# A change to a kernel

A Trainium2 kernel in raw Bass for eight cores. Each change is traced through the code before it is run; then its result is given, and at the end why.

## The inputs

From the reference program:

~~~python
kernel_name = 'mk_conv_preact_d4_conv_nhwc256_r4_4f69e1'
~~~

The reference program's inputs, by name, type and shape, before any split over the cores:

~~~text
x: float32 [2, 64, 64, 64]
L0_conv_kernel: float32 [3, 3, 2, 32, 64]
L0_conv_bias: float32 [64]
L1_conv_W: float32 [64, 64]
L2_conv_W: float32 [64, 64]
L3_conv_W_in: float32 [256, 64]
L3_conv_conv_w: float32 [128, 1, 4]
L3_conv_conv_b: float32 [128]
L3_conv_W_out: float32 [64, 128]
~~~

## The kernel

This version passes the check below. Parts that the changes do not touch are left out, as marked.

~~~python
from contextlib import ExitStack
import concourse.bass as bass
from concourse import mybir
F32 = mybir.dt.float32
F16 = mybir.dt.float16
U32 = mybir.dt.uint32
ALU = mybir.AluOpType
ACT = mybir.ActivationFunctionType
CORES = 8
B, IMG, C = 2, 64, 64
SHARES = CORES // B
T = IMG * IMG
HALVES = 2
HC = HALVES * C
HT = T // HALVES
HROWS = IMG // HALVES
QT = T // SHARES
SEAMS = SHARES
CTX = C // 2
LAYERS = 2
BANK = 512
CHUNKS = HT // BANK
TILES = T // 128
HTILES = HT // 128
DI = 128
TAPS = 4
GN_EPS = 1e-5
SIM_EPS = 1e-12
XN_SCALE = 256.0
P_SCALE = 2.0 ** 14
RELU_SCALE = P_SCALE ** 0.5 / XN_SCALE ** 2
T_SCALE = 16.0
EXPONENT = 0x7F800000
STEP_TILES = 4
GROUPS = T // BANK
PCOLS = STEP_TILES * BANK
COLUMNS = 2
def blocks_in_order():
    order = []
    for g in range(0, GROUPS, COLUMNS):
        own = range(g, g + COLUMNS)
        inner = [(a, q) for a in own for q in own if q <= a]
        if g:
            inner.sort(key=lambda block: block[0] == block[1])
        order += inner + [(a, q) for a in range(g + COLUMNS, GROUPS) for q in own]
    return order
BLOCKS = blocks_in_order()
STEPS = len(BLOCKS)
TURNED = [step for step, (a, g) in enumerate(BLOCKS) if a != g]
AHEAD = 2
TURN_LAG = 2
R_SLOTS, P_SLOTS, H_SLOTS, TURN_SLOTS = 2, 3, 3, 4
PAIRS = (0, 2)
Y_BANKS, Z_BANKS = (4, 5), (6, 7)
PARTIALS = [(g, a) for g in range(0, GROUPS, COLUMNS) for a in range(g + COLUMNS, GROUPS)]
def is_turned(step):
    return 0 <= step < STEPS and BLOCKS[step][0] != BLOCKS[step][1]
def turned_before(step):
    return sum(k < step for k in TURNED)
def partial_of(step):
    a, g = BLOCKS[step]
    first = g - g % COLUMNS
    return PARTIALS.index((first, a)) if a >= first + COLUMNS else None
def sum_order():
    order = []
    for step in range(STEPS + TURN_LAG):
        if is_turned(step - TURN_LAG):
            a, g = BLOCKS[step - TURN_LAG]
            n = partial_of(step - TURN_LAG)
            order.append(("turned", step - TURN_LAG, ("y", a) if n is None else ("z", n)))
        if step < STEPS:
            order.append(("direct", step, ("y", BLOCKS[step][1])))
    return order
SUMS = sum_order()
FIRST_SUM = {to: (kind, step) for kind, step, to in reversed(SUMS)}
LAST_SUM = {to: (kind, step) for kind, step, to in SUMS}
def emptied_after(to):
    kind, step = LAST_SUM[to]
    return min(step + (TURN_LAG if kind == "turned" else 0) + 1, STEPS - 1)
CROSSED = 2
NORMED = (slice(0, BANK), slice(BANK, 2 * BANK), slice(2 * BANK, HT))
SPREAD_BANKS = (4, 5)
VBATCH = 4
VALUE_BATCHES = HTILES // VBATCH
ROWS = BANK // IMG
LEAD = TAPS
STRIP_ROWS = HROWS + 2
TAP_ROWS = {0: 0, 2: CTX, 1: 2 * CTX}
CENTRE_ROW = 3 * CTX
NORM_PACK = 4
LAST_ROW = (HTILES // NORM_PACK - 1) * HALVES
CONST_WIDTHS = (128, HC, 128, LAST_ROW + 32, SEAMS)
START_WARM = 13
WARM_PRODUCTS = ((0, 11), (10, 3), (6, 8), (10, 12))
OWN = 4
PIECE = QT // OWN
def half_of(h):
    return slice(h * C, (h + 1) * C)
def chunk(n):
    return slice(n * BANK, (n + 1) * BANK)
def own_piece(n):
    return slice(n * PIECE, (n + 1) * PIECE)
def strip_part(n):
    return 0 if n == 0 else n * ROWS + 2, (n + 1) * ROWS + 2
STRIP_INNER = slice(1, IMG - 1)
STRIP_EDGES = (
    (slice(TAP_ROWS[0], TAP_ROWS[0] + CTX), slice(IMG - 1, IMG)),
    (slice(TAP_ROWS[2], TAP_ROWS[2] + CTX), slice(0, 1)),
    (slice(TAP_ROWS[1], CENTRE_ROW + CTX), slice(0, IMG, IMG - 1)),
)
class Chain:
    def __init__(self, eng, sem):
        self.eng, self.sem, self.n = eng, sem, 0
    def link(self, ins):
        self.n += 1
        ins.then_inc(self.sem, 1)
        self.eng.wait_ge(self.sem, self.n)
def build(nc, x, x_strips, constants, conv_k, conv_b, w1, w2, w_in, dw_w, dw_b, w_out, out):
    with ExitStack() as ctx:
        def sb(name, shape, dt=F32):
            return ctx.enter_context(nc.sbuf_tensor(name, shape, dt))
        def sem(name):
            return ctx.enter_context(nc.semaphore(name))
        X = sb("X", [HC, HT])
        Xn = sb("Xn", [HC, HT])
        Hn, Hsq = sb("Hn", [HC, HT]), sb("Hsq", [HC, HT])
        XS = sb("XS", [128, T], F16)
        XR = sb("XR", [128, T], F16)
        TS = sb("TS", [128, HALVES, HTILES, 2 * C], F16)
        consts = sb("consts", [128, sum(CONST_WIDTHS)])
        starts = [sum(CONST_WIDTHS[:i]) for i in range(len(CONST_WIDTHS))]
        ident, quad_mean, strip_mean, tile_rows, mask = (
            consts[:, a:a + n] for a, n in zip(starts, CONST_WIDTHS))
        ones = sb("ones", [128, 128])
        conv_w = sb("conv_w", [128, 3, C])
        conv_seam = sb("conv_seam", [128, 2, SEAMS, C])
        conv_bias = sb("conv_bias", [HC, 1])
        w_diag = sb("w_diag", [HC, LAYERS, HC])
        w_sq = sb("w_sq", [HC, LAYERS, HC])
        w_pow = sb("w_pow", [HC, LAYERS, HC])
        w_scaled = sb("w_scaled", [HC, LAYERS, HC])
        y_unscale = sb("y_unscale", [HC, LAYERS])
        w_in_nat = sb("w_in_nat", [DI, 2, C])
        w_out_nat = sb("w_out_nat", [C, DI])
        dw = sb("dw", [DI, TAPS])
        dw_bias = sb("dw_bias", [DI, 1])
        w_taps_nat = sb("w_taps_nat", [DI, TAPS, C])
        w_taps = sb("w_taps", [128, 2, DI])
        gate_abs = sb("gate_abs", [DI, C])
        gate_max = sb("gate_max", [DI, 1])
        gate_pow = sb("gate_pow", [DI, 1])
        gate_inv = sb("gate_inv", [DI, 1])
        gate_unscale = sb("gate_unscale", [DI, 1])
        gate_nat = sb("gate_nat", [DI, C])
        gate_t = sb("gate_t", [C, DI])
        gate_hi = sb("gate_hi", [2 * C, DI], F16)
        gate_lo = sb("gate_lo", [2 * C, DI], F16)
        w_outT = sb("w_outT", [DI, C])
        bn = sb("bn", [HC, CHUNKS, 6])
        mv = sb("mv", [HC, 2])
        gmean = sb("gmean", [HC, 1])
        dev2 = sb("dev2", [HC, 1])
        eps, unread = sb("eps", [HC, 1]), sb("unread", [HC, 1])
        gvar = sb("gvar", [HC, 1])
        gstd = sb("gstd", [HC, 1])
        rstd0 = sb("rstd0", [HC, 1])
        newton = sb("newton", [HC, 1])
        rhalf = sb("rhalf", [HC, 1])
        mhalf = sb("mhalf", [HC, 1])
        rstd = sb("rstd", [HC, 1])
        nshift = sb("nshift", [HC, 1])
        row_of = sb("row_of", [128, HTILES, HC])
        n2, nrm, nrt, inv = (sb(n, [128, 128]) for n in ("n2", "nrm", "nrt", "inv"))
        TW = sb("TW", [128, HALVES, HTILES, C])
        Rr = [sb(f"R{i}", [128, PCOLS])[:] for i in range(R_SLOTS)]
        Th = [sb(f"Th{i}", [128, PCOLS], F16)[:] for i in range(TURN_SLOTS)]
        Tl = [sb(f"Tl{i}", [128, PCOLS], F16)[:] for i in range(TURN_SLOTS)]
        Pp = [sb(f"P{i}", [128, PCOLS])[:] for i in range(P_SLOTS)]
        Ph = [sb(f"Ph{i}", [128, PCOLS], F16)[:] for i in range(H_SLOTS)]
        Pl = [sb(f"Pl{i}", [128, PCOLS], F16)[:] for i in range(H_SLOTS)]
        strips = sb("strips", [128, HALVES, STRIP_ROWS, IMG])
        strip = [strips[:, h] for h in range(HALVES)]
        seq = sb("seq", [2 * C, LEAD + QT])
        before = sb("before", [HC, TAPS - 1])
        Hs = sb("Hs", [2 * C, QT], F16)
        Su = [Xn[:, own_piece(n)] for n in range(OWN)]
        Sz = [Xn[:, own_piece(OWN + n)] for n in range(OWN)]
        Yg = [Hsq[:, own_piece(n)] for n in range(OWN)]
        PS = ctx.enter_context(nc.psum_tensor("PS", [128, 8, BANK], F32))
        def value_sums(v):
            return PS[:, v, :].rearrange("p (k h d) -> p h k d", h=HALVES, d=C)
        consts_loaded, conv_w_loaded, sim_w_loaded, ssm_w_loaded = (
            sem(n) for n in ("consts_loaded", "conv_w_loaded", "sim_w_loaded", "ssm_w_loaded"))
        x_loaded = [sem(f"x_loaded{n}") for n in range(CHUNKS)]
        strip_loaded = [sem(f"strip_loaded{n}") for n in range(CHUNKS)]
        row_of_zeroed, rows_of_ready = sem("row_of_zeroed"), sem("rows_of_ready")
        ones_ready, zeros_ready, seam_w_ready = sem("ones_ready"), sem("zeros_ready"), sem("seam_w_ready")
        dve_step, epi_step = sem("dve_step"), sem("epi_step")
        wsq_ready, wnorm_ready, wstd_in, wstd_ready, wscaled_ready = (
            sem(n) for n in ("wsq_ready", "wnorm_ready", "wstd_in", "wstd_ready", "wscaled_ready"))
        wgate_ready, gate_lo_ready = sem("wgate_ready"), sem("gate_lo_ready")
        wtaps_ready, wtapsT_ready, w_last_ready = sem("wtaps_ready"), sem("wtapsT_ready"), sem("w_last_ready")
        stats_ready, gmean_ready, dev2_ready, gvar_ready, std_ready, norm_ready = (
            sem(n) for n in ("stats_ready", "gmean_ready", "dev2_ready", "gvar_ready", "std_ready", "norm_ready"))
        strip_dve_ready, strip_act_ready, conv_ready, x_updated = (
            sem(n) for n in ("strip_dve_ready", "strip_act_ready", "conv_ready", "x_updated"))
        h_ready, hsq_ready, hsq_last_ready, n2_ready, n2max_ready, nrm_ready, inv_ready = (
            sem(n) for n in ("h_ready", "hsq_ready", "hsq_last_ready", "n2_ready", "n2max_ready", "nrm_ready", "inv_ready"))
        bc_ready, xn_ready = sem("bc_ready"), sem("xn_ready")
# ... lines 210 to 213 left out
        t_ready, thi_ready, tlo_ready = sem("t_ready"), sem("thi_ready"), sem("tlo_ready")
        s_ready, relu_done, sq_done, ph_done, pl_ready, pv_done, turned_used, x_added, y_used, z_used, tw_ready = (
            sem(n) for n in ("s_ready", "relu_done", "sq_done", "ph_done", "pl_ready", "pv_done", "turned_used", "x_added",
                             "y_used", "z_used", "tw_ready"))
        turned = [sem(f"turned{i}") for i in range(TURN_SLOTS)]
        def nth_turned(layer, step):
            return layer * len(TURNED) + turned_before(step)
        def wait_turned(eng, n):
            eng.wait_ge(turned[n % TURN_SLOTS], 32 * (n // TURN_SLOTS + 1))
        def wait_weights_used(eng, layer, step):
            if is_turned(step):
                eng.wait_ge(pl_ready, nth_turned(layer, step) + 1)
            else:
                eng.wait_ge(pv_done, layer * STEPS + step + 1)
        def wait_summed(eng, layer, to):
            kind, step = LAST_SUM[to]
            if kind == "turned":
                eng.wait_ge(turned_used, nth_turned(layer, step) + 1)
            else:
                eng.wait_ge(pv_done, layer * STEPS + step + 1)
        before_normed, before_ready, seq_first_ready, seq_second_ready, h_hi_ready, h_lo_ready = (
            sem(n) for n in ("before_normed", "before_ready", "seq_first_ready", "seq_second_ready", "h_hi_ready",
# ... lines 236 to 238 left out
        ZEROS = 5
        CONV_LOADS = 7
        block = ctx.enter_context(nc.Block())
        @block.sync
        def _(sp):
# ... lines 244 to 268 left out
            for layer in range(LAYERS):
# ... lines 270 to 275 left out
                for step in TURNED:
                    n = nth_turned(layer, step)
                    slot = n % TURN_SLOTS
                    if n >= TURN_SLOTS:
                        sp.wait_ge(turned_used, n - TURN_SLOTS + 1)
                    for part_ready, part, to in ((ph_done, Ph, Th), (pl_ready, Pl, Tl)):
                        sp.wait_ge(part_ready, n + 1)
                        sp.dma_start_transpose(to[slot].rearrange("p (k r) -> p k r", r=128),
                                               part[n % H_SLOTS]).then_inc(turned[slot], 16)
            for n in range(OWN):
                sp.wait_ge(x_final, n + 1)
# ... lines 287 to 327 left out
        def _(act):
            def group_std(done):
                act.wait_ge(gmean_ready, done)
                nc.scalar.activation(dev2[:], PS[:, 6, 0:1], ACT.Square, bias=mv[:, 0:1], scale=-1.0).then_inc(dev2_ready, 1)
                act.wait_ge(gvar_ready, done)
                nc.scalar.activation(gstd[:], PS[:, 4, 0:1], ACT.Sqrt, bias=eps[:]).then_inc(std_ready, 1)
# ... lines 334 to 344 left out
            for layer in range(LAYERS):
# ... lines 346 to 369 left out
                def relu(step):
                    at = layer * STEPS + step
                    if at >= R_SLOTS:
                        act.wait_ge(sq_done, at - R_SLOTS + 1)
                    for e in range(2):
                        bank = PAIRS[(at * 2 + e) % len(PAIRS)]
                        act.wait_ge(s_ready, at * 2 + e + 1)
                        nc.scalar.activation(Rr[at % R_SLOTS][:, e * 2 * BANK:(e + 1) * 2 * BANK],
                                             PS[:, bank:bank + 2, :].rearrange("p z n -> p (z n)"),
                                             ACT.Relu, scale=RELU_SCALE).then_inc(relu_done, 1)
                def square(step):
                    at = layer * STEPS + step
                    act.wait_ge(relu_done, at * 2 + 2)
                    if at >= P_SLOTS:
                        wait_weights_used(act, *divmod(at - P_SLOTS, STEPS))
                    nc.scalar.activation(Pp[at % P_SLOTS], Rr[at % R_SLOTS], ACT.Square).then_inc(sq_done, 1)
                relu(0)
                for step in range(STEPS):
                    if step + 1 < STEPS:
                        relu(step + 1)
                    square(step)
# ... lines 391 to 403 left out
        def _(dve):
# ... lines 405 to 414 left out
            def group_norm(done, mean_column=0):
                nc.vector.bn_aggr(mv[:], bn[:].rearrange("p n s -> p (n s)")).then_inc(stats_ready, 1)
                dve.wait_ge(dev2_ready, done)
                nc.vector.tensor_copy(gmean[:], PS[:, 6, mean_column:mean_column + 1])
                dve.wait_ge(std_ready, done)
                nc.vector.reciprocal(rstd0[:], gstd[:])
                link(nc.vector.tensor_scalar(gvar[:], PS[:, 4, 0:1], GN_EPS, None, ALU.add))
                nc.vector.scalar_tensor_tensor(out=newton[:], in0=rstd0[:], scalar=rstd0[:, 0:1], in1=gvar[:],
                                               op0=ALU.mult, op1=ALU.mult)
                nc.vector.tensor_scalar(rhalf[:], rstd0[:], -0.5, None, ALU.mult)
                link(nc.vector.scalar_tensor_tensor(out=mhalf[:], in0=gmean[:], scalar=0.5, in1=rstd0[:],
                                                    op0=ALU.mult, op1=ALU.mult))
                nc.vector.scalar_tensor_tensor(out=rstd[:], in0=newton[:], scalar=-3.0, in1=rhalf[:],
                                               op0=ALU.add, op1=ALU.mult)
                nc.vector.scalar_tensor_tensor(out=nshift[:], in0=newton[:], scalar=-3.0, in1=mhalf[:],
                                               op0=ALU.add, op1=ALU.mult).then_inc(norm_ready, 1)
            def normalised(out_, in_, rows):
                return nc.vector.tensor_scalar(out_, in_, gmean[rows, 0:1], rstd[rows, 0:1], ALU.subtract, ALU.mult)
            group_norm(1, mean_column=1)
            dve.wait_ge(norm_ready, 1)
# ... lines 435 to 443 left out
            def scale_value_weights():
                flat = "p l n -> p (l n)"
                dve.wait_ge(wnorm_ready, 1)
                nc.vector.tensor_scalar(w_pow[:].rearrange(flat), PS[:, 4, 0:LAYERS * HC], 1e-30, None,
                                        ALU.max).then_inc(wstd_in, 1)
                dve.wait_ge(wstd_ready, 1)
                bits = w_pow[:].rearrange(flat).bitcast(U32)
                link(nc.vector.tensor_scalar(bits, bits, EXPONENT, None, ALU.bitwise_and))
                mirrored = w_sq[:].rearrange(flat).bitcast(U32)
                link(nc.vector.tensor_scalar(mirrored, bits, EXPONENT, None, ALU.bitwise_xor))
                nc.vector.scalar_tensor_tensor(out=w_scaled[:], in0=w_diag[:], scalar=T_SCALE / 2, in1=w_sq[:],
                                               op0=ALU.mult, op1=ALU.mult).then_inc(wscaled_ready, 1)
            def output_scales():
                dve.wait_ge(wscaled_ready, 1)
                for l in range(LAYERS):
                    ins = nc.vector.scalar_tensor_tensor(out=w_sq[:, l, :], in0=w_pow[:, l, :],
                                                         scalar=1.0 / (T_SCALE * P_SCALE), in1=ident,
                                                         op0=ALU.mult, op1=ALU.mult)
                link(ins)
                link(nc.vector.tensor_reduce(out=y_unscale[:], in_=w_sq[:], axis=mybir.AxisListType.X, op=ALU.add))
            def last_weights():
                dve.wait_ge(ssm_w_loaded, 16 * 4)
                for i in range(TAPS):
                    ins = nc.vector.tensor_scalar(w_taps_nat[:, i, :], w_in_nat[:, 0, :], dw[:, TAPS - 1 - i:TAPS - i], None,
                                                  ALU.mult)
                ins.then_inc(wtaps_ready, 1)
                gate = w_in_nat[:, 1, :]
                link(nc.vector.scalar_tensor_tensor(out=gate_abs[:], in0=gate, scalar=-1.0, in1=gate, op0=ALU.mult,
                                                    op1=ALU.max))
                link(nc.vector.tensor_reduce(out=gate_max[:], in_=gate_abs[:], axis=mybir.AxisListType.X, op=ALU.max))
                link(nc.vector.tensor_scalar(gate_pow[:], gate_max[:], 1e-30, None, ALU.max))
                bits = gate_pow[:].bitcast(U32)
                link(nc.vector.tensor_scalar(bits, bits, EXPONENT, None, ALU.bitwise_and))
                link(nc.vector.reciprocal(gate_inv[:], gate_pow[:]))
                nc.vector.tensor_scalar(gate_unscale[:], gate_pow[:], 1.0 / (T_SCALE * XN_SCALE), None, ALU.mult)
                nc.vector.tensor_scalar(gate_nat[:], gate, gate_inv[:, 0:1], T_SCALE, ALU.mult, ALU.mult).then_inc(
                    wgate_ready, 1)
            def split_gate():
                dve.wait_ge(w_last_ready, 1)
                for half in (half_of(0), half_of(1)):
                    nc.vector.tensor_tensor(gate_lo[half, :], gate_t[:], gate_hi[0:C, :], ALU.subtract).then_inc(
                        gate_lo_ready, 1)
            dve.wait_ge(conv_w_loaded, 16 * CONV_LOADS)
            for n in range(CHUNKS):
                dve.wait_ge(conv_ready, n + 1)
                nc.vector.scalar_tensor_tensor(out=X[:, chunk(n)], in0=PS[:, n, :], scalar=conv_bias[:, 0:1],
                                               in1=X[:, chunk(n)], op0=ALU.add, op1=ALU.add).then_inc(x_updated, 1)
                dve.wait_ge(x_updated, n + 1)
                ins = nc.vector.bn_stats(bn[:, n, :], X[:, chunk(n)])
                if n == 0:
                    scale_value_weights()
            link(ins)
            added = 0
            for layer in range(LAYERS):
                group_norm(layer + 2)
                dve.wait_ge(norm_ready, layer + 2)
                for cols in NORMED:
                    normalised(Hn[:, cols], X[:, cols], slice(0, HC)).then_inc(h_ready, 1)
                dve.wait_ge(h_ready, (layer + 1) * len(NORMED))
                last = chunk(CHUNKS - 1)
                nc.vector.tensor_tensor(Hsq[:, last], Hn[:, last], Hn[:, last], ALU.mult).then_inc(hsq_last_ready, 1)
                dve.wait_ge(n2_ready, layer + 1)
                nc.vector.tensor_scalar(n2[:], PS[:, 7, 0:128], SIM_EPS, None, ALU.max).then_inc(n2max_ready, 1)
                dve.wait_ge(nrm_ready, layer + 1)
                link(nc.vector.reciprocal(nrm[:], nrm[:]))
                link(nc.vector.scalar_tensor_tensor(out=nrt[:], in0=nrm[:], scalar=-0.5 * XN_SCALE, in1=nrm[:],
                                                    op0=ALU.mult, op1=ALU.mult))
                link(nc.vector.tensor_tensor(nrt[:], nrt[:], n2[:], ALU.mult))
                nc.vector.scalar_tensor_tensor(out=inv[:], in0=nrt[:], scalar=1.5 * XN_SCALE, in1=nrm[:],
                                               op0=ALU.add, op1=ALU.mult).then_inc(inv_ready, 1)
                def value_parts(half):
                    dve.wait_ge(tw_ready, (layer + 1) * VALUE_BATCHES)
                    nc.vector.tensor_copy(TS[:, half, :, 0:C], TW[:, half]).then_inc(thi_ready, 1)
                    dve.wait_ge(thi_ready, layer * HALVES + half + 1)
                    nc.vector.tensor_tensor(TS[:, half, :, C:2 * C], TW[:, half], TS[:, half, :, 0:C],
                                            ALU.subtract).then_inc(tlo_ready, 1)
                def unit_vectors(i):
                    dve.wait_ge(bc_ready, layer * CHUNKS + i + 1)
                    cols = chunk(i)
                    nc.vector.tensor_tensor(Xn[:, cols], PS[:, SPREAD_BANKS[i % 2], :], Hn[:, cols], ALU.mult).then_inc(
                        xn_ready, 1)
                def unit_vectors_lo(i):
                    rows, cols = half_of(0), chunk(i)
                    dve.wait_ge(hi_ready[0], layer * CHUNKS + i + 1)
                    nc.vector.tensor_tensor(XR[rows, cols], Xn[rows, cols], XS[rows, cols], ALU.subtract).then_inc(
                        lo_ready[0], 1)
                    dve.wait_ge(lo_ready[0], layer * CHUNKS + i + 1)
                    nc.vector.tensor_copy(XS[C:HC, cols], XR[rows, cols]).then_inc(lo_crossed, 1)
                for i in range(CROSSED):
                    unit_vectors(i)
                for i in range(CROSSED):
                    unit_vectors_lo(i)
                for i in range(CROSSED, CHUNKS):
                    unit_vectors(i)
                    rows, cols = half_of(0), chunk(i)
                    dve.wait_ge(xn_ready, layer * CHUNKS + i + 1)
                    nc.vector.tensor_copy(XS[rows, cols], Xn[rows, cols]).then_inc(hi_ready[0], 1)
                    dve.wait_ge(hi_ready[0], layer * CHUNKS + i + 1)
                    nc.vector.tensor_copy(XR[C:HC, cols], XS[rows, cols])
                    unit_vectors_lo(i)
                def part_hi(step):
                    at, n = layer * STEPS + step, nth_turned(layer, step)
                    dve.wait_ge(sq_done, at + 1)
                    if n >= H_SLOTS:
                        before_layer, before_n = divmod(n - H_SLOTS, len(TURNED))
                        dve.wait_ge(pv_done, before_layer * STEPS + TURNED[before_n] + 1)
                        wait_turned(dve, n - H_SLOTS)
                    nc.vector.tensor_copy(Ph[n % H_SLOTS], Pp[at % P_SLOTS]).then_inc(ph_done, 1)
                def part_lo(step):
                    at, n = layer * STEPS + step, nth_turned(layer, step)
                    dve.wait_ge(ph_done, n + 1)
                    nc.vector.tensor_tensor(Pl[n % H_SLOTS], Pp[at % P_SLOTS], Ph[n % H_SLOTS],
                                            ALU.subtract).then_inc(pl_ready, 1)
                def add_to_image(group, bank, freed, part):
                    nonlocal added
                    rows, cols = half_of(group // CHUNKS), chunk(group % CHUNKS)
                    dve.wait_ge(x_added, added)
                    ins = nc.vector.scalar_tensor_tensor(
                        out=X[rows, cols], in0=PS[part * C:(part + 1) * C, bank, :],
                        scalar=y_unscale[rows, layer:layer + 1], in1=X[rows, cols], op0=ALU.mult, op1=ALU.add)
                    ins.then_inc(x_added, 1)
                    added += 1
                    if part:
                        dve.wait_ge(x_added, added)
                        dve.sem_inc(freed, 1)
                def add_sums(group):
                    wait_summed(dve, layer, ("y", group))
                    for part in range(2):
                        add_to_image(group, Y_BANKS[group % len(Y_BANKS)], y_used, part)
                def add_partial(n):
                    wait_summed(dve, layer, ("z", n))
                    for part in range(2):
                        add_to_image(PARTIALS[n][1], Z_BANKS[n % len(Z_BANKS)], z_used, part)
                def statistics(n):
                    return nc.vector.bn_stats(bn[:, n, :], X[:, chunk(n)])
                for step in range(STEPS):
                    if is_turned(step):
                        part_hi(step)
                        part_lo(step)
                    if step == 0:
                        value_parts(0)
                    if step == 4:
                        value_parts(1)
                    if (layer, step) == (0, 6):
                        output_scales()
                    if (layer, step) == (0, 16):
                        last_weights()
                    if (layer, step) == (1, 6):
                        split_gate()
                    for n in range(len(PARTIALS)):
                        if emptied_after(("z", n)) == step:
                            add_partial(n)
                    for group in range(GROUPS):
                        if emptied_after(("y", group)) == step:
                            add_sums(group)
                            if group >= CHUNKS:
                                dve.wait_ge(x_added, added)
                                ins = statistics(group - CHUNKS)
                link(ins)
            group_norm(LAYERS + 2)
            dve.wait_ge(norm_ready, LAYERS + 2)
            own = half_of(0)
            for n in range(OWN):
                at = LEAD - 1 + n * PIECE
                normalised(seq[0:C, at:at + PIECE], X[own, own_piece(n)], own).then_inc(seq_first_ready, 1)
            for n in range(OWN):
                tokens = seq[0:C, LEAD - 1 + n * PIECE:LEAD - 1 + (n + 1) * PIECE]
                dve.wait_ge(seq_first_ready, n + 1)
                nc.vector.tensor_scalar(Hs[0:C, own_piece(n)], tokens, XN_SCALE, None, ALU.mult).then_inc(h_hi_ready, 1)
                dve.wait_ge(h_hi_ready, n + 1)
                nc.vector.scalar_tensor_tensor(out=Hs[C:2 * C, own_piece(n)], in0=tokens, scalar=XN_SCALE,
                                               in1=Hs[0:C, own_piece(n)], op0=ALU.mult, op1=ALU.subtract).then_inc(
                    h_lo_ready, 1)
            def into_image(n):
                dve.wait_ge(o_ready, n + 1)
                nc.vector.tensor_tensor(X[own, own_piece(n)], PS[0:C, 4 + n, 0:PIECE], X[own, own_piece(n)],
                                        ALU.add).then_inc(x_final, 1)
            for n in range(OWN):
                dve.wait_ge(silu_done, n + 1)
                nc.vector.scalar_tensor_tensor(out=Yg[n], in0=Su[n], scalar=4.0, in1=Sz[n],
                                               op0=ALU.mult, op1=ALU.mult).then_inc(gated_ready, 1)
                if n >= 1:
                    into_image(n - 1)
            into_image(OWN - 1)
        @block.tensor
        def _(pe):
            mm = nc.tensor.matmul
            def keep_warm(products):
                for _ in range(products):
                    mm(PS[:, 7, 0:128], ones[:], ones[:], start=True, stop=True)
            def group_means(done, means=quad_mean):
                keep_warm(WARM_PRODUCTS[done - 1][0])
                pe.wait_ge(stats_ready, done)
                ins = mm(PS[:, 6, 0:1], quad_mean, mv[:, 0:1], start=True, stop=True)
                if means is not quad_mean:
                    ins = mm(PS[:, 6, 1:2], means, mv[:, 0:1], start=True, stop=True)
                ins.then_inc(gmean_ready, 1)
                mm(PS[:, 4, 0:1], means, mv[:, 1:2], start=True, stop=False)
                pe.wait_ge(dev2_ready, done)
                mm(PS[:, 4, 0:1], means, dev2[:], start=False, stop=True).then_inc(gvar_ready, 1)
                keep_warm(WARM_PRODUCTS[done - 1][1])
            pe.wait_ge(ones_ready, 1)
            keep_warm(START_WARM)
            pe.wait_ge(consts_loaded, 16)
            group_means(1, strip_mean)
            pe.wait_ge(conv_w_loaded, 16 * CONV_LOADS)
            pe.wait_ge(zeros_ready, ZEROS)
            for n in range(CHUNKS):
                pe.wait_ge(strip_dve_ready, n + 1)
                pe.wait_ge(strip_act_ready, n + 1)
                seam_above = n % 2 == 0
                seam_ky, full_ky = (0, 2) if seam_above else (2, 0)
                beside = slice(0, IMG) if seam_above else slice(BANK - IMG, BANK)
                rest = slice(IMG, BANK) if seam_above else slice(0, BANK - IMG)
                def operand(h, ky, cols):
                    first = n * ROWS + ky + cols.start // IMG
                    return strip[h][:, first:first + (cols.stop - cols.start) // IMG, :].rearrange("p r w -> p (r w)")
                for h in range(HALVES):
                    mm(PS[half_of(h), n, :], conv_w[:, 1, :], operand(h, 1, slice(0, BANK)), start=True, stop=False)
                for h in range(HALVES):
                    mm(PS[half_of(h), n, rest], conv_w[:, seam_ky, :], operand(h, seam_ky, rest), start=False, stop=False)
                pe.wait_ge(seam_w_ready, 2 * SEAMS)
                for h in range(HALVES):
                    seam = (h * CHUNKS + n + 1) // 2 % SEAMS
                    mm(PS[half_of(h), n, beside], conv_seam[:, 0 if seam_above else 1, seam, :],
                       operand(h, seam_ky, beside), start=False, stop=False)
                for h in range(HALVES):
                    ins = mm(PS[half_of(h), n, :], conv_w[:, full_ky, :], operand(h, full_ky, slice(0, BANK)), start=False,
                             stop=True)
                ins.then_inc(conv_ready, 1)
                if n == 0:
                    pe.wait_ge(wsq_ready, 1)
                    mm(PS[:, 4, 0:LAYERS * HC], ones[:], w_sq[:].rearrange("p l n -> p (l n)"), start=True,
                       stop=True).then_inc(wnorm_ready, 1)
            def transpose_last_weights():
                pe.wait_ge(wtaps_ready, 1)
                for s in range(2):
                    nc.tensor.transpose(PS[:, 3, s * DI:(s + 1) * DI],
                                        w_taps_nat[:, 2 * s:2 * s + 2, :].rearrange("d t c -> d (t c)"), ident)
                pe.wait_ge(wgate_ready, 1)
                nc.tensor.transpose(PS[0:C, 3, 2 * DI:3 * DI], gate_nat[:], ident)
                nc.tensor.transpose(PS[:, 3, 3 * DI:3 * DI + C], w_out_nat[:], ident[0:C, 0:C]).then_inc(
                    wtapsT_ready, 1)
            for layer in range(LAYERS):
                if layer == 1:
                    transpose_last_weights()
                group_means(layer + 2)
                def values(v):
                    for i in range(VBATCH):
                        k = v * VBATCH + i
                        ins = mm(PS[:, v, i * HC:(i + 1) * HC],
                                 Hn[:, k * 128:(k + 1) * 128], w_scaled[:, layer, :], start=True, stop=True)
                    ins.then_inc(t_ready, 1)
                def spread(i):
                    if i >= 2:
                        pe.wait_ge(xn_ready, layer * CHUNKS + i - 1)
                    for k in range(STEP_TILES):
                        ins = mm(PS[:, SPREAD_BANKS[i % 2], k * 128:(k + 1) * 128], row_of[:, i * STEP_TILES + k, :], inv[:],
                                 start=True, stop=True)
                    ins.then_inc(bc_ready, 1)
                if layer == 0:
                    pe.wait_ge(rows_of_ready, HTILES // NORM_PACK)
                if layer == 0:
                    pe.wait_ge(wscaled_ready, 1)
                pe.wait_ge(h_ready, layer * len(NORMED) + 1)
                values(0)
                for n in range(CHUNKS):
                    if n < CHUNKS - 1:
                        pe.wait_ge(hsq_ready, layer * (CHUNKS - 1) + n + 1)
                    else:
                        pe.wait_ge(hsq_last_ready, layer + 1)
                    for k in range(n * HTILES // CHUNKS, (n + 1) * HTILES // CHUNKS):
                        at = LAST_ROW - k // NORM_PACK * HALVES
                        rows = slice(k % NORM_PACK * 32, (k % NORM_PACK + 1) * 32)
                        ins = mm(PS[rows, 7, 0:128], tile_rows[:, at:at + 32], Hsq[:, k * 128:(k + 1) * 128],
                                 start=(k < NORM_PACK), stop=(k >= HTILES - NORM_PACK))
                ins.then_inc(n2_ready, 1)
                pe.wait_ge(h_ready, (layer + 1) * len(NORMED))
                for v in range(1, VALUE_BATCHES):
                    if layer == 1 and v == VALUE_BATCHES - 1:
                        pe.wait_ge(w_last_ready, 1)
                    values(v)
                pe.wait_ge(inv_ready, layer + 1)
                for i in range(CHUNKS):
                    spread(i)
                def similarities(step):
                    a, g = BLOCKS[step]
                    queries, at = chunk(g), layer * STEPS + step
                    if a >= CHUNKS:
                        pe.wait_ge(moved1[a - CHUNKS], (layer + 1) * 32)
                    else:
                        if a < CROSSED:
                            pe.wait_ge(hi_crossed, layer * CROSSED + a + 1)
                        pe.wait_ge(lo_crossed, layer * CHUNKS + a + 1)
                    for jj in range(STEP_TILES):
                        pair = at * 2 + jj // 2
                        bank = PAIRS[pair % len(PAIRS)] + jj % 2
                        if jj % 2 == 0 and step * 2 + jj // 2 >= len(PAIRS):
                            pe.wait_ge(relu_done, pair - len(PAIRS) + 1)
                        if step == 0:
                            pe.wait_ge(tw_ready, layer * VALUE_BATCHES + jj + 1)
# ... lines 745 to 748 left out
                        if jj % 2 == 1:
                            ins.then_inc(s_ready, 1)
                def values_of(group, tile):
                    return divmod(group * STEP_TILES + tile, HTILES)
                def wait_bank(kind, step, to):
                    if FIRST_SUM[to] != (kind, step):
                        return
                    if to[0] == "z":
                        n = layer * len(PARTIALS) + to[1]
                        if n >= len(Z_BANKS):
                            pe.wait_ge(z_used, n - len(Z_BANKS) + 1)
                    else:
                        n = layer * GROUPS + to[1]
                        if n >= len(Y_BANKS):
                            pe.wait_ge(y_used, n - len(Y_BANKS) + 1)
                def weighted_sums(step):
                    a, g = BLOCKS[step]
                    n, to = nth_turned(layer, step), ("y", g)
                    pe.wait_ge(pl_ready, n + 1)
                    pe.wait_ge(tlo_ready, layer * HALVES + a // CHUNKS + 1)
                    wait_bank("direct", step, to)
                    first, last = FIRST_SUM[to] == ("direct", step), LAST_SUM[to] == ("direct", step)
                    for jj in range(STEP_TILES):
                        half, tile = values_of(a, jj)
                        for part in (Ph, Pl):
                            ins = mm(PS[:, Y_BANKS[g % len(Y_BANKS)], :], TS[:, half, tile, :],
                                     part[n % H_SLOTS][:, jj * BANK:(jj + 1) * BANK],
                                     start=(first and jj == 0 and part is Ph),
                                     stop=(last and jj == STEP_TILES - 1 and part is Pl))
                    ins.then_inc(pv_done, 1)
                def whole_weighted_sums(step):
                    a, g = BLOCKS[step]
                    at, to = layer * STEPS + step, ("y", g)
                    pe.wait_ge(sq_done, at + 1)
                    if step == 0:
                        pe.wait_ge(xn_ready, (layer + 1) * CHUNKS)
                    wait_bank("direct", step, to)
                    first, last = FIRST_SUM[to] == ("direct", step), LAST_SUM[to] == ("direct", step)
                    for jj in range(STEP_TILES):
                        half, tile = values_of(a, jj)
                        ins = mm(PS[half_of(jj % 2), Y_BANKS[g % len(Y_BANKS)], :], TW[:, half, tile, :],
                                 Pp[at % P_SLOTS][:, jj * BANK:(jj + 1) * BANK], start=(first and jj < 2),
                                 stop=(last and jj >= STEP_TILES - 2))
                    ins.then_inc(pv_done, 1)
                def turned_sums(step):
                    a, g = BLOCKS[step]
                    n, partial = nth_turned(layer, step), partial_of(step)
                    to = ("y", a) if partial is None else ("z", partial)
                    bank = Y_BANKS[a % len(Y_BANKS)] if partial is None else Z_BANKS[partial % len(Z_BANKS)]
                    wait_turned(pe, n)
                    wait_bank("turned", step, to)
                    first, last = FIRST_SUM[to] == ("turned", step), LAST_SUM[to] == ("turned", step)
                    for b in range(STEP_TILES):
                        half, tile = values_of(g, b)
                        for part in (Th, Tl):
                            keys = part[n % TURN_SLOTS].rearrange("p (j b r) -> p b j r", j=STEP_TILES, r=128)[:, b]
                            ins = mm(PS[:, bank, :].rearrange("p (j r) -> p j r", r=128), TS[:, half, tile, :], keys,
                                     start=(first and b == 0 and part is Th),
                                     stop=(last and b == STEP_TILES - 1 and part is Tl))
                    ins.then_inc(turned_used, 1)
                for step in range(STEPS + TURN_LAG):
                    for similar in range(0 if step == 0 else step + AHEAD, min(step + AHEAD + 1, STEPS)):
                        similarities(similar)
                    if is_turned(step - TURN_LAG):
                        turned_sums(step - TURN_LAG)
                    if step < STEPS:
                        if is_turned(step):
                            weighted_sums(step)
                        else:
                            whole_weighted_sums(step)
                pe.wait_ge(z_used, (layer + 1) * len(PARTIALS))
            group_means(LAYERS + 2)
            pe.wait_ge(w_last_ready, 1)
            pe.wait_ge(gate_lo_ready, 2)
            pe.wait_ge(before_ready, 2)
            def out_product(n):
                pe.wait_ge(gated_ready, n + 1)
                mm(PS[0:C, 4 + n, 0:PIECE], w_outT[:], Yg[n], start=True, stop=True).then_inc(o_ready, 1)
# ... lines 827 to 840 left out
_WEIGHTS = ['L0_conv_kernel', 'L0_conv_bias', 'L1_conv_W', 'L2_conv_W', 'L3_conv_W_in', 'L3_conv_conv_w',
            'L3_conv_conv_b', 'L3_conv_W_out']
def kernel(**inputs):
# ... lines 844 to 849 left out
    weights = {f"in_{name}_dram": _np.ascontiguousarray(inputs[name]) for name in _WEIGHTS}
    group_of = _np.arange(HC) % C // 2
    strip_group = _np.concatenate([_np.arange(CTX)] * 3 + [_np.arange(CTX, C)]) // 2
    fixed = [_np.eye(128, dtype=x.dtype)]
    fixed += [((group_of[:, None] == to[None, :]) / 4).astype(x.dtype) for to in (group_of, strip_group)]
    fixed += [(_np.arange(HC)[:, None] // C + LAST_ROW == _np.arange(LAST_ROW + 32)[None, :]).astype(x.dtype)]
    cores = []
    for core in range(CORES):
        b, q = divmod(core, SHARES)
        turned = _np.roll(x[b], -q * turn, axis=0)
        rows = turned.reshape(HALVES, HT, C).transpose(0, 2, 1).reshape(HC, HT)
        strips = _np.zeros((128, HALVES, STRIP_ROWS, IMG), dtype=x.dtype)
        for h in range(HALVES):
            near = _np.take(turned, range(h * HROWS - 1, (h + 1) * HROWS + 1), axis=0, mode="wrap").transpose(2, 0, 1)
            strips[TAP_ROWS[0]:TAP_ROWS[0] + CTX, h, :, 1:] = near[:CTX, :, :-1]
            strips[TAP_ROWS[1]:TAP_ROWS[1] + CTX, h] = near[:CTX]
# ... lines 866 to 868 left out
        seams[:, (SHARES - q) % SHARES] = 0.0
        cores.append({"in_x_dram": _np.ascontiguousarray(rows), "in_strips_dram": strips,
                      "in_constants_dram": _np.concatenate(fixed + [seams], axis=1), **weights})
    nc = _bacc.Bacc("TRN2", target_bir_lowering=False, num_devices=CORES)
    args = [nc.dram_tensor(name, a.shape, _mybir.dt.from_np(a.dtype), kind="ExternalInput").ap()
            for name, a in cores[0].items()]
    args.append(nc.dram_tensor("out_0_dram", (C, QT), _mybir.dt.float32, kind="ExternalOutput").ap())
    build(nc, *args)
    r = _run(nc, cores, core_ids=list(range(CORES)))
    quarters = _np.stack([r.results[core]["out_0_dram"] for core in range(CORES)])
    return _np.ascontiguousarray(quarters.transpose(0, 2, 1)).reshape(x.shape)
~~~

## The check

Each version is built for the chip and then run in the instruction-level simulator with its race detector on. The run must end, and the outputs must be finite and agree with the reference within bounds. A version can fail by a data race, a semaphore race, a deadlock, NaN or inf, wrong values, a read of memory that it has not written, or a refusal by the build. The simulator fills memory that was never written with NaN and refuses most reads of bytes that still belong to an earlier tile.

## Change 1, to the kernel above

~~~diff
--- before.py
+++ after.py
@@ -34,7 +34,7 @@
 STEP_TILES = 4
 GROUPS = T // BANK
 PCOLS = STEP_TILES * BANK
-COLUMNS = 2
+COLUMNS = 1
 def blocks_in_order():
     order = []
     for g in range(0, GROUPS, COLUMNS):
@@ -50,8 +50,8 @@
 AHEAD = 2
 TURN_LAG = 2
 R_SLOTS, P_SLOTS, H_SLOTS, TURN_SLOTS = 2, 3, 3, 4
-PAIRS = (0, 2)
-Y_BANKS, Z_BANKS = (4, 5), (6, 7)
+PAIRS = (0, 2, 6)
+Y_BANKS, Z_BANKS = (4,), (5,)
 PARTIALS = [(g, a) for g in range(0, GROUPS, COLUMNS) for a in range(g + COLUMNS, GROUPS)]
 def is_turned(step):
     return 0 <= step < STEPS and BLOCKS[step][0] != BLOCKS[step][1]
@@ -74,9 +74,13 @@
 SUMS = sum_order()
 FIRST_SUM = {to: (kind, step) for kind, step, to in reversed(SUMS)}
 LAST_SUM = {to: (kind, step) for kind, step, to in SUMS}
-def emptied_after(to):
-    kind, step = LAST_SUM[to]
-    return min(step + (TURN_LAG if kind == "turned" else 0) + 1, STEPS - 1)
+EMPTIED = [[] for _ in range(STEPS)]
+for kind, step, to in SUMS:
+    if LAST_SUM[to] == (kind, step):
+        EMPTIED[min(step + (TURN_LAG if kind == "turned" else 0) + 1, STEPS - 1)].append(to)
+def group_of(to):
+    return PARTIALS[to[1]][1] if to[0] == "z" else to[1]
+LAST_ADDED = {group_of(to): to for added in EMPTIED for to in added}
 CROSSED = 2
 NORMED = (slice(0, BANK), slice(BANK, 2 * BANK), slice(2 * BANK, HT))
 SPREAD_BANKS = (4, 5)
@@ -584,21 +588,21 @@
                         value_parts(0)
                     if step == 4:
                         value_parts(1)
-                    if (layer, step) == (0, 6):
+                    if (layer, step) == (0, 1):
                         output_scales()
                     if (layer, step) == (0, 16):
                         last_weights()
                     if (layer, step) == (1, 6):
                         split_gate()
-                    for n in range(len(PARTIALS)):
-                        if emptied_after(("z", n)) == step:
-                            add_partial(n)
-                    for group in range(GROUPS):
-                        if emptied_after(("y", group)) == step:
+                    for to in EMPTIED[step]:
+                        group = group_of(to)
+                        if to[0] == "z":
+                            add_partial(to[1])
+                        else:
                             add_sums(group)
-                            if group >= CHUNKS:
-                                dve.wait_ge(x_added, added)
-                                ins = statistics(group - CHUNKS)
+                        if group >= CHUNKS and LAST_ADDED[group] == to:
+                            dve.wait_ge(x_added, added)
+                            ins = statistics(group - CHUNKS)
                 link(ins)
             group_norm(LAYERS + 2)
             dve.wait_ge(norm_ready, LAYERS + 2)
~~~

### Trace

1. The hunks in order.
 - `COLUMNS` goes from 2 to 1, which alters `BLOCKS`, `TURNED` and `PARTIALS`.
 - `PAIRS` becomes (0, 2, 6), `Y_BANKS` (4,) and `Z_BANKS` (5,), which touches all eight PSUM banks and the waits on `relu_done`, `y_used` and `z_used`.
 - `emptied_after` is replaced by the lists `EMPTIED`, plus `group_of` and `LAST_ADDED`.
 - `output_scales()` moves from (0, 6) to (0, 1), touching `w_sq` and `y_unscale`.
 - The Vector loop now empties in `EMPTIED` order, with `statistics` keyed on `LAST_ADDED`.

2. Tables. `GROUPS` is 8. Column 0 gives steps 0..7 = (0,0)..(7,0). Column 1 starts at step 8, then come 15, 21, 26, 30, 33 and 35. `STEPS` is 36, with 8 diagonal and 28 turned. `PARTIALS` has 28 entries in block order, so each turned block has its own z. Every y group receives only direct sums, the diagonal one first. `FIRST_SUM` and `LAST_SUM` of a z are the same turned step.

3. Names. `kernel` assigns a local array called `group_of`. Does it shadow the new function inside `build`? The assignment is local to `kernel`, and `build` looks the name up at module level. The module-level loop variables `kind`, `step` and `to` are rebound as parameters or locals wherever printed functions use them. This closes.

4. Score banks. `PAIRS[pair % len(PAIRS)]` on TensorE and `PAIRS[(at * 2 + e) % len(PAIRS)]` on ScalarE agree. Pairs 0, 1, 2 take banks 0-1, 2-3, 6-7. Pair 3 (step 1, jj 2) waits `relu_done` >= 1, which is pair 0's read of banks 0-1. At layer 1, `at` = 36 gives pair 72, and 72 % 3 = 0, so step 0 again uses banks 0..3 and its `tw_ready` waits of jj + 1 match banks jj. Pair 75 waits `relu_done` >= 73, the read of pair 72.

5. Can pair 2 write banks 6-7 with no wait while another engine still reads them? Bank 6 held group means: ScalarE's read is closed by `dev2_ready`, and VectorE's `gmean` copy precedes its later work. Bank 7 held `n2`: VectorE's read increments `n2max_ready`, and `inv_ready` follows from it. TensorE waits `inv_ready` before `spread`, hence before all similarities. In the other direction, `keep_warm` writes bank 7 after the layer. Step 35 uses pairs 70 (banks 2-3) and 71 (banks 6-7), and `whole_weighted_sums(35)` waits `sq_done` for it, which follows both relu reads. The same wait covers bank 3 for `transpose_last_weights`. No conflict on either side.

6. Bank 4 and bank 5 at the start of a layer. `spread` fills both, and VectorE reads them in `unit_vectors`. Step 0 is whole and waits `xn_ready` at (layer+1)*4 before its first product, and z sums come later on the same queue. The next layer's `group_means` and `spread` follow `stats_ready`, which comes after all image additions.

7. Reuse of the single banks. For y, n = layer*8+g waits `y_used` >= n; for z, n = layer*28+index waits `z_used` >= n. `freed` is incremented only after part 1's `x_added`, when both reads have ended. In `turned_sums`, `start` is set only on b 0 with `Th`, and each product covers all 512 columns. In the whole sums `start` is set on jj 0 and 1 on different partition halves; the Trainium skill's PSUM page clears bits per bank and written quadrant, so the two halves do not clear each other, and bank 5 is separate.

8. Is there a wait cycle with one z bank? Take turned step k, no diagonal near. TensorE at loop k+2 waits for z of k-1. VectorE adds that at step k+2, after `part_hi(k+2)`. That needs similarities k+2, issued at loop k, and the product of a turned step at most k-1. The add waits `turned_used` of k-1, reached at loop k+1. Similarities k+4, issued just before at loop k+2, need relu of step k+3's first half at most. That needs square k+1, which needs `pl_ready` or `pv_done` of k-2. All are earlier, so no cycle. SP's slot wait is on a turned sum four back.

9. Across a column, at step 8: `EMPTIED[8]` is z of step 5, then y 0. TensorE loop 8 runs turned 6, which needs z of step 5 added; that add waits only for loop 7's turned sum. Direct 8 then needs y 0, whose last product is step 7. At the end, `EMPTIED[35]` is z(32), y6, y7, z(34). Loop 34 provides z(32) and y6's last sum. Emptying y6 frees direct 35, y7 follows, and turned 34 at loop 36 needs z(32) already emptied. The final wait is for 28 or 56 `z_used`, all given.

10. `output_scales` at step 1. The first addition is z of step 1, emptied at step 4, so step 6 would have been late and step 1 is in time. It overwrites `w_sq` after `wscaled_ready`, which closes the read into `w_scaled`; TensorE's read of `w_sq` ended at `wnorm_ready`. The `link` calls order the reduction into `y_unscale` before later use.

11. Values and keys. `weighted_sums(4)` is now first to use half 1 and waits `tlo_ready`. VectorE runs `value_parts(1)` at step 4 before that step's adds, and loop 4's turned 2 needs only z of step 1, which waits on loop 3. Similarities for a = 4 at step 4 wait `moved1[0]`. Query groups are always awaited as keys in column 0. Lines 745 to 748 and those feeding `moved1` are left out, so their operands are not judged.

12. Statistics. Group 4 last receives y4 at step 30, group 5 y5 at 33, group 6 y6 at 35, group 7 z(34) at 35. `LAST_ADDED` picks exactly these, as it walks the same order. Groups 0..3 finish earlier, group 3 at step 26. Each `bn_stats` waits `x_added`, and the last is group 7's, which `link(ins)` closes.

13. `P_SLOTS` and `H_SLOTS` reuse goes through `divmod` and `TURNED`. At layer 1 the squares at 36, 37, 38 wait on steps 33 (whole), 34 (turned) and 35 (whole) by the matching semaphore.

14. No fault was found. The riskiest new access is the unwaited pair 2 in banks 6-7, closed by `pe.wait_ge(inv_ready, layer + 1)`. The riskiest wait is the single z bank, closed by the `EMPTIED` order. The forecast is a pass, with some doubt for lines left out.

Verdict before the run: it passes the check (chance of passing: 90 in 100).

### Result

The version passed the check.

## Why change 1 passed

A near version failed with a data race:

~~~text
RaceCondition: Single-core race (core 0)
WRITE(X) without proper synchronization with prior op READ(X) which is DVE instruction #228, but this WRITE is only synchronized with DVE instructions through #227.
Prior Instruction I-1708 : DVE BNStats wait:S[x_added]>=70 out=[dt.float32@bn_set+18:[[24, 128], [1, 6]]] in=[dt.float32@X_set+1536:[[2048, 128], [1, 512]]]  update:S[dve_step]++1
[cut]
~~~

From that version to this one:

~~~diff
--- before.py
+++ after.py
@@ -79,4 +79,7 @@
     if LAST_SUM[to] == (kind, step):
         EMPTIED[min(step + (TURN_LAG if kind == "turned" else 0) + 1, STEPS - 1)].append(to)
+def group_of(to):
+    return PARTIALS[to[1]][1] if to[0] == "z" else to[1]
+LAST_ADDED = {group_of(to): to for added in EMPTIED for to in added}
 CROSSED = 2
 NORMED = (slice(0, BANK), slice(BANK, 2 * BANK), slice(2 * BANK, HT))
@@ -592,12 +595,13 @@
                     if (layer, step) == (1, 6):
                         split_gate()
-                    for kind, n in EMPTIED[step]:
-                        if kind == "z":
-                            add_partial(n)
+                    for to in EMPTIED[step]:
+                        group = group_of(to)
+                        if to[0] == "z":
+                            add_partial(to[1])
                         else:
-                            add_sums(n)
-                        if kind == "y" and n >= CHUNKS:
+                            add_sums(group)
+                        if group >= CHUNKS and LAST_ADDED[group] == to:
                             dve.wait_ge(x_added, added)
-                            ins = statistics(n - CHUNKS)
+                            ins = statistics(group - CHUNKS)
                 link(ins)
             group_norm(LAYERS + 2)
~~~

The easiest break was the order of group 7's statistics and its last addition. With `COLUMNS = 1`, every off-diagonal block is a partial of its own. `EMPTIED[35]` runs z of step 32, y6, y7, then z of step 34, and that last partial belongs to group 7. The passing version takes statistics only when `LAST_ADDED[group] == to`, after `dve.wait_ge(x_added, added)`, so group 7's come after z of step 34.

The near version took them after y7. Its message fits: `bn_set+18` is the fourth set of six, and `X_set+1536` is the fourth chunk. A layer makes 36 additions of two parts, 72 in all, so a wait for 70 leaves exactly the two parts of step 34's partial, in layer 0. The message does not name the writer, but those two parts are the only writes to `X` between that read and `link(ins)`. `add_to_image` waits for earlier additions, never for a `bn_stats`, and `link(ins)` waits on that read only at the layer's end.

The deciding rule, from the message, is that between two VectorE instructions an unsynchronised write after a read races, even though both are on one engine. The code adds a second harm (not run): those statistics would omit the last partial.

On a chip. No chip run of this version is shown, and a pass in the simulator leaves that open.

The trace in hindsight. Step 12 decided it: it lists y4 at 30, y5 at 33, y6 and z of step 34 at 35, and notes that `LAST_ADDED` picks these. The recount agrees, though step 12 did not say what an early `bn_stats` would cost, and step 14 ranked other places as riskiest. Steps 4, 8, 9 and 13 recount correctly: pair 75 waits for 73, the z wait refers to an emptied earlier step, and the last waits are 28 and 56. 

Step 11 left open the operands in the omitted lines. The pass settles that doubt for the simulator only.

To carry over. When a change reorders which partial sum reaches a buffer last, list the additions per group at the final step and check that any statistic reading the group follows the last of them, with a wait between that read and every later write.
